# A change to a kernel

A Trainium2 kernel in raw Bass. Each change is traced through the code before it is run; then its result is given, and at the end why.

## The inputs

From the reference program:

~~~python
kernel_name = 'mk_gnn_preln_d1_gnn_r8_b86b4c'
_drawn_inputs = setup_inputs
def setup_inputs(seed: int=0):
    np.random.seed(seed)
    _w = jnp.asarray
    def _rec_inputs():
        import jax
        import jax.numpy as jnp
        _gk = jax.random.key(seed)
        x = -0.000202 + 1 * jax.random.normal(jax.random.fold_in(_gk, 1), (12500, 64), jnp.float32)
        src = jax.random.randint(jax.random.fold_in(_gk, 2), (400000,), 0, 12500, jnp.int32)
        dst = jax.random.randint(jax.random.fold_in(_gk, 3), (400000,), 0, 12500, jnp.int32)
        _o = jnp.argsort(dst, stable=True)
        src = src[_o]
        dst = dst[_o]
        return (x, src, dst)
    x, src, dst = _rec_inputs()
    def _L0_gnn_setup():
        import jax, jax.numpy as jnp
        import numpy as np
        N = 12500
        E = 150000
        D = 64
        L = 3
        key = jax.random.key(seed)
        ks = jax.random.split(key, 8)
        s = 1.0 / np.float32(np.sqrt(D))
        x = jax.random.normal(ks[0], (N, D), jnp.float32)
        edge_index = jax.random.randint(ks[1], (2, E), 0, N, dtype=jnp.int32)
        W1 = jax.random.normal(ks[2], (L, D, D), jnp.float32) * s
        b1 = jnp.zeros((L, D), jnp.float32)
        W2 = jax.random.normal(ks[3], (L, D, D), jnp.float32) * s
        b2 = jnp.zeros((L, D), jnp.float32)
        Wf = jax.random.normal(ks[4], (D, D), jnp.float32) * s
        bf = jnp.zeros((D,), jnp.float32)
        return {'x': x, 'edge_index': edge_index, 'W1': W1, 'b1': b1, 'W2': W2, 'b2': b2, 'Wf': Wf, 'bf': bf}
    _L0_gnn_all = _L0_gnn_setup()
    _L0_gnn_in = {k: v for k, v in _L0_gnn_all.items() if k in ('W1', 'b1', 'W2', 'b2', 'Wf', 'bf')}
    del _L0_gnn_all
    return {'x': x, 'src': src, 'dst': dst, 'L0_gnn_W1': _L0_gnn_in['W1'], 'L0_gnn_b1': _L0_gnn_in['b1'], 'L0_gnn_W2': _L0_gnn_in['W2'], 'L0_gnn_b2': _L0_gnn_in['b2'], 'L0_gnn_Wf': _L0_gnn_in['Wf'], 'L0_gnn_bf': _L0_gnn_in['bf']}
def setup_inputs(seed=0):
    import zlib
    import numpy as np
    out = dict(_drawn_inputs(seed))
    spreads = {'L0_gnn_b1': (0.0, 0.1), 'L0_gnn_b2': (0.0, 0.1), 'L0_gnn_bf': (0.0, 2.0)}
    factors = {'x': 119.276}
    for name, (base, spread) in spreads.items():
        noise = np.random.default_rng([zlib.crc32(name.encode()), seed]).standard_normal(out[name].shape)
        drawn = base * np.exp(spread * noise) if base else spread * noise
        out[name] = jnp.asarray(drawn.astype(out[name].dtype))
    for name, factor in factors.items():
        out[name] = (out[name] * factor).astype(out[name].dtype)
    return out
~~~

## The kernel

This version passes the check below. Parts that the changes do not touch are left out, as marked.

~~~python
from contextlib import ExitStack
import numpy as np
import concourse.bass as bass
from concourse import mybir
from concourse.alu_op_type import AluOpType as ALU
F32, F16, F8 = mybir.dt.float32, mybir.dt.float16, mybir.dt.float8e4
I32, U16, U8 = mybir.dt.int32, mybir.dt.uint16, mybir.dt.uint8
ACT = mybir.ActivationFunctionType
AX = mybir.AxisListType
ds = bass.ds
P = 128
N, D, L, E = 12500, 64, 3, 400000
KT = -(-N // P)
NP = KT * P
TAIL = N - (KT - 1) * P
GN = 4
HALF = NP // 2
HALF_T = KT // 2
HI = P // GN
LO = HALF // HI
TG = P // GN
MAIN, OVER = 128, 64
WIN = MAIN + OVER
GRAN = 16
ROWS = E // GRAN
FAN = 32
TOP = -(-ROWS // FAN)
LAST_START = ROWS - WIN // GRAN
WT = -(-KT * TG // P)
PAIRS = TG // 2
TRIO = 3
WAVE = 4
MAINS = 2 * WAVE
WKEYS = WAVE * TRIO
BATCH = 2
KINDS = 3
KEYS = KINDS * PAIRS * TRIO
NIBBLE = 16
COUNT_UNIT = 2.0 ** -9
LO_BITS = 9
PK = 100
PC = E // PK
ROUND = 12582912.0
BIG = 1 << 24
HOTS = 4
PSLOTS = 3
BUILD = KT // 2
TB = PAIRS // BATCH
IB = 2 * TB
TW = PAIRS // WAVE
IW = 2 * TW
WB = WAVE // BATCH
KEEP_LAG = 2
WITH = LO + 2
NB = 448
SBB = 4
SBC = NB * SBB
SBH = SBC // 2
SBT = SBC // P
SB = NP // SBC
CK = 7
CH = KT // CK
RING = 4
WIDE = 2
SLOT_LOADS = [len(range(s, CH, RING)) for s in range(RING)]
ORDER = [c for c in range(CH) if c % SB < SB - 1] + [SB - 1, CH - 1]
EARLY = CH - 2
EARLY_PEAKS = 2 * (SB - 1)
SCALED = 2.0 ** 10
SCALED_LIMIT = 2.0 ** 15
EPS = 1e-5
LN_SUM_TO_MEAN = 1.0 / D
def gnn_kernel(nc, x, src, dst, W1, b1, W2, b2, Wf, bf, out):
    ctx = ExitStack()
    with ctx:
        def sb(name, shape, dt):
            return ctx.enter_context(nc.sbuf_tensor(name, shape, dt))
        def sem(name):
            return ctx.enter_context(nc.semaphore(name))
        def scratch(name, shape, dt):
            return nc.dram_tensor(name, shape, dt, kind="Internal").ap()
# ... lines 82 to 90 left out
        hT = sb("hT", [P, NP], F32)
        msg = sb("msg", [P, KT, D], F32)
        parts = sb("parts", [P, KT, P], F16)
# ... lines 94 to 101 left out
        ident16 = sb("ident16", [P, P], F16)
        ones = sb("ones", [P, P], F32)
        ones16 = sb("ones16", [P, 2], F16)
        iota = sb("iota", [P, LO], F16)
        node_i = sb("node_i", [P, WT], I32)
        node = sb("node", [P, WT], F32)
        node_hi = sb("node_hi", [P, WT], F32)
        cnt = sb("cnt", [P, WT], F32)
        row = sb("row", [P, WT], F32)
        row_i = sb("row_i", [P, WT], I32)
# ... lines 112 to 119 left out
        ARENA = 95232
        arena = sb("arena", [P, ARENA], U8)
        def view(at, shape, dt, rows=P):
            size = {F32: 4, I32: 4, F16: 2, U8: 1}[dt]
            n = size * int(np.prod(shape))
            assert at % 4 == 0 and at + n <= ARENA
            v = arena[0:rows, at:at + n].bitcast(dt)
            if len(shape) == 2:
                v = v.rearrange("p (a b) -> p a b", a=shape[0])
            if len(shape) == 3:
                v = v.rearrange("p (a b c) -> p a b c", a=shape[0], b=shape[1])
            return v, at + n
        dst_t, at = view(0, [PC], I32, PK)
        src_t, at = view(at, [PC], I32, PK)
        pa, at = view(at, [PC], F32, PK)
        pb, at = view(at, [PC], F32, PK)
        pc, at = view(at, [PC], I32, PK)
        firsts, at = view(at, [ROWS // PK], I32, PK)
        first_i, at = view(at, [TOP], I32, 1)
        first_f, at = view(at, [TOP], F32, 1)
        keys, at = view(0, [4 * WT, KEYS], F16)
        win, end = view(at, [WT, WIN], I32)
        win_row, end = view(end, [WT, WIN], I32)
        win_rowf = win_row.bitcast(F32)
        fan, end = view(end, [WT, FAN], I32)
        fan_f, _ = view(at, [WT, FAN], F32)
        compare, _ = view(at, [TOP], F32)
        col_key, end = view(ARENA - 2 * KINDS * WT * 2 * P, [WT, 2 * P], F16)
        row_key, end = view(end, [WT, 2 * P], F16)
        weight, end = view(end, [WT, 2 * P], F16)
        assert end <= ARENA
        hot_c, at = view(at, [HOTS, WKEYS, WITH], F16)
        hot_r, at = view(at, [HOTS, WKEYS, P], F16)
        stage, at = view(at, [2 * TG, LO], U8)
        key_now = sb("key_now", [P, 2, KEYS, 2], F16)
# ... lines 155 to 157 left out
        row_edges, _ = view(ARENA - 2 * BUILD * IB * 2 * BATCH, [BUILD * IB, 2 * BATCH], F16)
        ring, at = view(0, [RING, CK * SBH], U8)
        spread, at = view(at, [WIDE, 2, CK * SBH], U8)
        zP, at = view(at, [SBC], F32)
        U, at = view(at, [SBC], F32, D)
        hN, at = view(at, [SBC], F32, D)
        V, at = view(at, [SBC], F32, D)
        x_t, at = view(at, [SBT, D], F32)
        out_t, at = view(at, [SBT, D], F32)
        tile_h, at = view(0, [D], F32)
        tile_agg, at = view(at, [D], F32)
        tile_x, at = view(at, [D], F32)
        tile_z, at = view(at, [D], F32)
        tile_hn, at = view(at, [D], F32)
        tile_m, at = view(at, [D], F32)
        zT_g, at = view(at, [P], F32, D)
        uT_g, at = view(at, [P], F32, D)
        hT_g, at = view(at, [P], F32, D)
        vT_g, at = view(at, [P], F32, D)
        e_dst, at = view(at, [1], I32)
        e_src, at = view(at, [1], I32)
        e_to, at = view(at, [1], I32)
        e_srcf, at = view(at, [1], F32)
        e_seen, at = view(at, [1], F32)
        e_msg, at = view(at, [D], F32)
        e_agg, at = view(at, [D], F32)
        e_diag, at = view(at, [P], F32)
        e_same, at = view(at, [P], F32)
        e_before, at = view(at, [P], F32)
        below, at = view(at, [P], F32)
        ps = ctx.enter_context(nc.psum_tensor("ps", [P, 8, 512], F32))
        s = {n: sem(n) for n in (
            "dst_loaded", "src_loaded", "x_loaded", "weights_loaded", "constants_made", "pad_made", "x_padded",
            "firsts_made", "firsts_stored", "tops_loaded", "tops_cast", "tops_spread",
            "packed_made", "packed_stored", "rows_found", "fans_gathered", "starts_found", "windows_gathered",
            "vector_chain", "variance_made", "root_made", "h0_made", "h0_stored", "h0_turned", "h0_kept", "h_zeroed",
            "keys_made", "keys_turned", "keys_kept", "keys_copied", "overs_copied", "rows_made", "hots_made", "overs_weighted", "inverses_made", "batch_multiplied", "batch_kept",
            "counts_stored_0", "counts_stored_1",
            "h_copied", "hidden0_done", "hidden0_kept", "message0_done", "message_kept",
            "peak_found", "peak_made", "peak_shared", "scale_made", "upper_made", "parts_made",
# ... lines 198 to 202 left out
            "tensor", "scalar", "vector", "loaded", "stored", "zeros_made", "agg_cleared", "below_made")}
        es = [{n: sem(f"edges_{n}_{l}") for n in (
            "dst_loaded", "src_loaded", "messages", "sums", "vector", "tensor", "added")} for l in range(L)]
        counts_loaded = [sem(f"counts_loaded_{r}") for r in range(RING)]
        counts_stored = [s["counts_stored_0"], s["counts_stored_1"]]
        chain = [0]
        def link(ins, eng):
            chain[0] += 1
            ins.then_inc(s["vector_chain"], 1)
            eng.wait_ge(s["vector_chain"], chain[0])
        passed = {e: sem(f"waits_passed_{e}") for e in ("sync", "scalar", "tensor", "gpsimd")}
        def wait_alone(eng, semaphore, value):
            eng.wait_ge(semaphore, value)
            if not isinstance(value, int):
                eng.sem_inc(passed[{"SP": "sync", "Activation": "scalar", "PE": "tensor", "Pool": "gpsimd"}[eng.engine.name]], 1)
        TILE_SIGNALS = {"tensor": [3] + [6] * (L - 1) + [4], "scalar": [2] + [4] * (L - 1) + [3],
                        "vector": [2] + [3] * (L - 1) + [3], "loaded": [16] + [32] * (L - 1) + [48],
                        "stored": [16] + [32] * (L - 1) + [16]}
        EDGE_CHUNKS = E // P
        def tiles_before(kind, l, t):
            each = TILE_SIGNALS[kind]
            return t * each[l + 1] + KT * sum(each[:l + 1])
        def general(eng, tile, edges):
            eng.wait_ge(s["verdict"], 1)
            fine = eng.value_load(good_i[0:1, 0:1], min_val=0, max_val=1)
            with eng.If(fine < 1):
                for l in range(-1, L):
                    if tile is not None:
                        with eng.Fori(0, KT - 1) as i:
                            tile(l, i)
                        tile(l, KT - 1)
                    if edges is not None and l < L - 1:
                        edges(l + 1)
        block = ctx.enter_context(nc.Block())
        @block.sync
        def _(sp):
            sp.dma_start(dst_t, dst.rearrange("(p c) -> p c", p=PK)).then_inc(s["dst_loaded"], 16)
            sp.dma_start(src_t, src.rearrange("(p c) -> p c", p=PK)).then_inc(s["src_loaded"], 16)
            weights = [(W1s[0:D], W1.rearrange("l k m -> k l m")), (W1s[D:P], W1.rearrange("l k m -> k l m")),
                       (W2s[:], W2.rearrange("l k m -> k l m")), (Wfs[:], Wf), (b1s[:], b1.rearrange("l d -> d l")),
# ... lines 243 to 259 left out
            sp.wait_ge(s["h0_made"], 1)
            sp.dma_start(h0_dram.rearrange("(k p) d -> p k d", p=P), msg[:]).then_inc(s["h0_stored"], 16)
            with sp.Fori(0, BUILD) as i:
                for u in range(2):
                    wait_alone(sp, s["batch_kept"], i * IB + (u + 1) * TB)
                    sp.dma_start(counts_dram[ds(i * 2 + u, 1)].rearrange("k g p n -> p (k g) n"),
                                 stage[:, u * TG:(u + 1) * TG, :]).then_inc(counts_stored[u], 16)
            sp.wait_ge(counts_stored[0], 16 * BUILD)
            sp.wait_ge(counts_stored[1], 16 * BUILD)
            def load_stretch(sbase, l, first):
                g = sbase + l * SB
                for c in range(CH):
                    r = c % RING
# ... lines 273 to 327 left out
            def edges(l):
                sp.wait_ge(gs["stored"], tiles_before("stored", l, 0))
                sp.wait_ge(gs["zeros_made"], 1)
                sp.dma_start(agg_dram.rearrange("(k p) d -> p k d", p=P), msg[:]).then_inc(gs["agg_cleared"], 16)
                sp.wait_ge(gs["agg_cleared"], 16 * (l + 1))
                with sp.Fori(0, EDGE_CHUNKS) as c:
                    sp.dma_start(e_dst, dst[ds(c * P, P)].unsqueeze(1)).then_inc(es[l]["dst_loaded"], 16)
                    sp.dma_start(e_src, src[ds(c * P, P)].unsqueeze(1)).then_inc(es[l]["src_loaded"], 16)
                    wait_alone(sp, es[l]["added"], c * 16 + 16)
            general(sp, tile, edges)
        @block.gpsimd
        def _(pool):
            nc.gpsimd.memset(msg[:, KT - 1, :], 0.0).then_inc(s["x_padded"], 1)
            pool.wait_ge(s["x_padded"], 1)
            pool.dma_start(msg[:, 0:KT - 1, :], x[0:(KT - 1) * P, :].rearrange("(k p) d -> p k d", p=P)).then_inc(
                s["x_loaded"], 16)
            pool.dma_start(msg[0:TAIL, KT - 1, :], x[(KT - 1) * P:N, :]).then_inc(s["x_loaded"], 16)
            nc.gpsimd.memset(pad_i[:], BIG).then_inc(s["pad_made"], 1)
            nc.gpsimd.memset(ones16[:], 1.0).then_inc(s["constants_made"], 1)
            nc.gpsimd.memset(ones[:], 1.0).then_inc(s["constants_made"], 1)
            nc.gpsimd.iota(iota[:], pattern=[[1, LO]], base=0, channel_multiplier=0,
                           allow_small_or_imprecise_dtypes=True).then_inc(s["constants_made"], 1)
            nc.gpsimd.iota(node_i[:], pattern=[[GN * P, WT]], base=0, channel_multiplier=GN).then_inc(
                s["constants_made"], 1)
            pool.wait_ge(s["constants_made"], 4)
            nc.gpsimd.affine_select(out=ident[:], in_=ones[:], compare_op=ALU.is_equal, fill=0.0, base=0,
                                    pattern=[[-1, P]], channel_multiplier=1).then_inc(s["constants_made"], 1)
            pool.wait_ge(s["constants_made"], 5)
            nc.gpsimd.tensor_copy(ident16[:], ident[:]).then_inc(s["constants_made"], 1)
            pool.wait_ge(s["constants_made"], 6)
            nc.gpsimd.memset(hT[D:P, :], 0.0).then_inc(s["h_zeroed"], 1)
            pool.wait_ge(s["h_zeroed"], 1)
            pool.wait_ge(s["rows_found"], 1)
            pool.wait_ge(s["firsts_stored"], 32)
            for t in range(WT):
                pool.indirect_dma_start(fan[:, t, :], None, firsts_dram.rearrange("(r f) -> r f", f=FAN),
                                        bass.IndirectOffsetOnAxis(ap=row_i[:, t:t + 1], axis=0)).then_inc(
                    s["fans_gathered"], 16)
            pool.wait_ge(s["starts_found"], 1)
            pool.wait_ge(s["packed_stored"], 16)
            for t in range(WT):
                pool.indirect_dma_start(win[:, t, :], None, packed_dram.rearrange("(r f) -> r f", f=GRAN),
                                        bass.IndirectOffsetOnAxis(ap=start_i[:, t:t + 1], axis=0)).then_inc(
                    s["windows_gathered"], 16)
            pool.wait_ge(s["h0_kept"], -(-KT // 4))
            pool.wait_ge(s["keys_kept"], WT)
            def copy_keys(i, u, first):
                if not first:
                    pool.wait_ge(s["hots_made"], ((i - 1) * 2 + u + 1) * TW)
                tile_keys = keys[:, ds(i * 2 + u, 1), :].rearrange("p a k -> p (a k)")
                nc.gpsimd.tensor_copy(key_now[:, u, :, :], tile_keys.unsqueeze(2).to_broadcast([P, KEYS, 2])).then_inc(
                    s["keys_copied"], 1)
                if not first:
                    pool.wait_ge(s["overs_weighted"], ((i - 1) * 2 + u + 1) * TB)
                weights = tile_keys[:, 2 * PAIRS * TRIO:].rearrange("p (b c) -> p b c", c=WKEYS)[:, :, MAINS:WKEYS]
                nc.gpsimd.tensor_copy(over_weight[:, u, :, :], weights).then_inc(s["overs_copied"], 1)
            def prepare(i, first):
                if not first:
                    pool.wait_ge(s["hidden0_done"], i)
                nc.gpsimd.tensor_copy(hS[:], hT[0:D, ds(i * 2 * P, 2 * P)]).then_inc(s["h_copied"], 1)
                for q in range(IW):
                    u, slot = q // TW, q % HOTS
                    if q % TW == 0:
                        wait_alone(pool, s["keys_copied"], i * 2 + u + 1)
                    if not first or q >= HOTS:
                        wait_alone(pool, s["batch_multiplied"], i * IB + (q - HOTS + 1) * WB)
# ... lines 394 to 422 left out
            def edges(l):
                if l == 0:
                    nc.gpsimd.affine_select(out=below, in_=ones[:], compare_op=ALU.is_gt, fill=0.0, base=0,
                                            pattern=[[-1, P]], channel_multiplier=1).then_inc(gs["below_made"], 1)
                with pool.Fori(0, EDGE_CHUNKS) as c:
                    wait_alone(pool, es[l]["dst_loaded"], c * 16 + 16)
                    pool.indirect_dma_start(e_msg, None, m_dram, bass.IndirectOffsetOnAxis(ap=e_dst, axis=0)).then_inc(
                        es[l]["messages"], 16)
                    wait_alone(pool, es[l]["src_loaded"], c * 16 + 16)
                    pool.indirect_dma_start(e_agg, None, agg_dram, bass.IndirectOffsetOnAxis(ap=e_src, axis=0)).then_inc(
                        es[l]["sums"], 16)
                    wait_alone(pool, es[l]["vector"], c * 7 + 7)
                    pool.indirect_dma_start(agg_dram, bass.IndirectOffsetOnAxis(ap=e_to, axis=0), e_agg, None,
                                            bounds_check=NP - 1, oob_is_err=False).then_inc(es[l]["added"], 16)
            general(pool, None, edges)
        @block.vector
        def _(dve):
            v = nc.vector
            dve.wait_ge(s["dst_loaded"], 16)
            v.tensor_copy(firsts, dst_t.rearrange("p (c g) -> p c g", g=GRAN)[:, :, 0]).then_inc(s["firsts_made"], 1)
            dve.wait_ge(s["src_loaded"], 16)
            link(v.tensor_scalar(pa, src_t, 1.0 / LO, -0.5 + 1.0 / 1024, ALU.mult, ALU.add), dve)
            link(v.tensor_scalar(pb, pa, ROUND, ROUND, ALU.add, ALU.subtract), dve)
            link(v.scalar_tensor_tensor(pc, pb, -float(LO), src_t, ALU.mult, ALU.add), dve)
            link(v.tensor_scalar(pa, src_t, float(HALF), HI - 0.5, ALU.is_ge, ALU.mult), dve)
            link(v.tensor_tensor(pb, pb, pa, ALU.subtract), dve)
            link(v.scalar_tensor_tensor(pa, dst_t, float(HI), pb, ALU.mult, ALU.add), dve)
            link(v.tensor_scalar(dst_t, pa, float(1 << LO_BITS), None, ALU.mult), dve)
            v.tensor_tensor(pc, dst_t, pc, ALU.bitwise_or).then_inc(s["packed_made"], 1)
            dve.wait_ge(s["constants_made"], 4)
            link(v.tensor_copy(node[:], node_i[:]), dve)
            link(v.tensor_scalar(node_hi[:], node[:], float(HI), None, ALU.mult), dve)
            dve.wait_ge(s["tops_loaded"], 16)
            v.tensor_copy(first_f, first_i).then_inc(s["tops_cast"], 1)
            dve.wait_ge(s["tops_spread"], 1)
            dve.wait_ge(s["packed_stored"], 16)
            half = TOP // 2
            tops = ps[:, 0:2, 0:half]
            comp = compare.rearrange("p (a b) -> p a b", a=2)
            for t in range(WT):
                link(v.tensor_scalar(comp, tops, node[:, t:t + 1], None, ALU.is_lt), dve)
                link(v.tensor_reduce(cnt[:, t:t + 1], comp, AX.XY, ALU.add), dve)
            link(v.tensor_scalar(row[:], cnt[:], -1.0, 0.0, ALU.add, ALU.max), dve)
            v.tensor_copy(row_i[:], row[:]).then_inc(s["rows_found"], 1)
            dve.wait_ge(s["x_loaded"], 32)
            sq = parts[:].rearrange("p k c -> p (k c)").bitcast(F32).rearrange("p (k d) -> p k d", d=D)
            mean, var, inv, tmp = (stat[:, j, :] for j in range(4))
            def wide(a):
                return a.unsqueeze(2).to_broadcast([P, KT, D])
            link(v.tensor_reduce(mean, msg[:], AX.X, ALU.add), dve)
            link(v.tensor_scalar(mean, mean, LN_SUM_TO_MEAN, None, ALU.mult), dve)
            link(v.tensor_tensor(msg[:], msg[:], wide(mean), ALU.subtract), dve)
            link(v.tensor_tensor(sq, msg[:], msg[:], ALU.mult), dve)
            link(v.tensor_reduce(var, sq, AX.X, ALU.add), dve)
            v.tensor_scalar(var, var, LN_SUM_TO_MEAN, EPS, ALU.mult, ALU.add).then_inc(s["variance_made"], 1)
            dve.wait_ge(s["root_made"], 1)
            link(v.reciprocal(inv, inv), dve)
            link(v.tensor_tensor(tmp, inv, inv, ALU.mult), dve)
            link(v.tensor_tensor(tmp, tmp, var, ALU.mult), dve)
            link(v.tensor_scalar(tmp, tmp, -0.5, 1.5, ALU.mult, ALU.add), dve)
            link(v.tensor_tensor(inv, inv, tmp, ALU.mult), dve)
            v.scalar_tensor_tensor(msg[:], msg[:], 0.0, wide(inv), ALU.max, ALU.mult).then_inc(s["h0_made"], 1)
            dve.wait_ge(s["fans_gathered"], 16 * WT)
            nodes = node[:].unsqueeze(2).to_broadcast([P, WT, FAN])
            link(v.tensor_tensor(fan_f, fan, nodes, ALU.is_lt), dve)
            link(v.tensor_reduce(cnt[:], fan_f, AX.X, ALU.add), dve)
            link(v.tensor_scalar(cnt[:], cnt[:], -1.0, 0.0, ALU.add, ALU.max), dve)
            link(v.scalar_tensor_tensor(row[:], row[:], float(FAN), cnt[:], ALU.mult, ALU.add), dve)
            v.tensor_scalar(start_i[:], row[:], float(LAST_START), None, ALU.min).then_inc(s["starts_found"], 1)
            dve.wait_ge(s["windows_gathered"], 16 * WT)
            link(v.tensor_scalar(win_row, win, LO_BITS, None, ALU.arith_shift_right), dve)
            link(v.tensor_scalar(win, win, (1 << LO_BITS) - 1, None, ALU.bitwise_and), dve)
            link(v.tensor_tensor(win_rowf, win_row, node_hi[:].unsqueeze(2).to_broadcast([P, WT, WIN]),
                                 ALU.subtract), dve)
            link(v.tensor_scalar(row_key[:, :, 0:WIN], win_rowf, float(P), -1.0, ALU.min, ALU.max), dve)
            link(v.tensor_scalar(win_rowf, win, float(1 << (LO_BITS - 1)), NIBBLE - 1.0, ALU.is_ge, ALU.mult), dve)
            link(v.tensor_scalar(weight[:, :, 0:WIN], win_rowf, 1.0, None, ALU.add), dve)
            link(v.tensor_scalar(win, win, (1 << (LO_BITS - 1)) - 1, None, ALU.bitwise_and), dve)
            link(v.tensor_copy(col_key[:, :, 0:WIN], win), dve)
            for key in (row_key, weight):
                link(v.tensor_copy(key[:, :, WIN:2 * P], key[:, :, MAIN:WIN]), dve)
            v.tensor_copy(col_key[:, :, WIN:2 * P], col_key[:, :, MAIN:WIN]).then_inc(s["keys_made"], 1)
            for t in range(WT):
                dve.wait_ge(s["keys_turned"], t + 1)
                bank = ps[:, 4 + t % 4, :].bitcast(F16).rearrange("p (a g) -> p a g", a=8)
                to = keys[:, 4 * t:4 * t + 4, :]
                for j in range(KINDS):
                    kind = to[:, :, j * PAIRS * TRIO:(j + 1) * PAIRS * TRIO].rearrange("p k (b c) -> p k b c", c=WKEYS)
                    v.tensor_copy(kind[:, :, :, 0:MAINS],
                                  bank[:, 2 * j, :].rearrange("p (k b c) -> p k b c", k=4, c=MAINS))
                    over = bank[:, 2 * j + 1, :].rearrange("p (k b pair two) -> p k b pair two", k=4, pair=WAVE, two=2)
                    v.tensor_copy(kind[0:OVER, :, :, MAINS:WKEYS], over[0:OVER, :, :, :, 0])
                    last = v.tensor_copy(kind[OVER:P, :, :, MAINS:WKEYS], over[OVER:P, :, :, :, 1])
                last.then_inc(s["keys_kept"], 1)
            dve.wait_ge(s["keys_kept"], WT)
            def hot_tile(i, first):
                def compare_keys(out, width, key):
                    v_shape = [P, WKEYS, width // 2, 2]
                    return v.tensor_tensor(
                        out.rearrange("p c (m two) -> p c m two", two=2),
                        iota[:, 0:width].rearrange("p (m two) -> p m two", two=2).unsqueeze(1).to_broadcast(v_shape),
                        key.unsqueeze(2).to_broadcast(v_shape), ALU.is_equal)
# ... lines 525 to 686 left out
            def edges(l):
                with dve.Fori(0, EDGE_CHUNKS) as c:
# ... lines 689 to 699 left out
                    dve.wait_ge(es[l]["vector"], c * 7 + 5)
                    v.scalar_tensor_tensor(e_to, e_seen, 65536.0, e_srcf, ALU.mult, ALU.add).then_inc(
                        es[l]["vector"], 1)
                    dve.wait_ge(es[l]["tensor"], c * 2 + 2)
                    dve.wait_ge(es[l]["sums"], c * 16 + 16)
                    v.tensor_tensor(e_agg, e_agg, ps[:, 7, 0:D], ALU.add).then_inc(es[l]["vector"], 1)
            general(dve, tile, edges)
        @block.scalar
        def _(act):
            a = nc.scalar
            act.wait_ge(s["variance_made"], 1)
            a.activation(stat[:, 2, :], stat[:, 1, :], ACT.Sqrt).then_inc(s["root_made"], 1)
            for n in range(-(-KT // 4)):
                w = min(4, KT - 4 * n) * P
                act.wait_ge(s["h0_turned"], n + 1)
                last = a.copy(hT[0:D, n * 4 * P:n * 4 * P + w], ps[0:D, 2 + n % 2, 0:w])
                last.then_inc(s["h0_kept"], 1)
            act.wait_ge(s["weights_loaded"], 16 * 8)
            def weight_overs(i, q):
                slot = q // WB % HOTS
                if q % TB == 0:
                    wait_alone(act, s["overs_copied"], i * 2 + q // TB + 1)
                if q % WB == 0:
                    wait_alone(act, s["rows_made"], i * IW + q // WB + 1)
                for n in range(q % WB * BATCH, (q % WB + 1) * BATCH):
                    rows = hot_r[:, slot, MAINS + n, :]
                    last = a.activation(rows, rows, ACT.Copy, scale=over_weight[:, q // TB, q // WB % TW, n:n + 1])
                last.then_inc(s["overs_weighted"], 1)
# ... lines 728 to 801 left out
            def tile(l, i):
                pe_before = tiles_before("tensor", l, i)
                relu, plain = ACT.Relu, ACT.Identity
                act.wait_ge(gs["tensor"], pe_before + 1)
                a.copy(zT_g, ps[0:D, 0, 0:P]).then_inc(gs["scalar"], 1)
                if l >= 0:
                    act.wait_ge(gs["tensor"], pe_before + 2)
                    a.activation(uT_g, ps[0:D, 1, 0:P], relu, bias=b1s[:, l:l + 1]).then_inc(gs["scalar"], 1)
                    act.wait_ge(gs["tensor"], pe_before + 3)
                    a.activation(hT_g, ps[0:D, 2, 0:P], plain, bias=b2s[:, l:l + 1]).then_inc(gs["scalar"], 1)
                if l < L - 1:
                    act.wait_ge(gs["tensor"], pe_before + (2 if l == -1 else 5))
                    a.activation(vT_g, ps[0:D, 4, 0:P], relu, bias=b1s[:, l + 1:l + 2]).then_inc(gs["scalar"], 1)
            general(act, tile, None)
        @block.tensor
        def _(pe):
            t = nc.tensor
            pe.wait_ge(s["constants_made"], 6)
            pe.wait_ge(s["tops_cast"], 1)
            half = TOP // 2
            for j in range(2):
                last = t.matmul(ps[:, j, 0:half], ones[0:1, :], first_f[:, j * half:(j + 1) * half], start=True, stop=True)
            last.then_inc(s["tops_spread"], 1)
            pe.wait_ge(s["h0_made"], 1)
            for n in range(-(-KT // 4)):
                if n >= 2:
                    pe.wait_ge(s["h0_kept"], n - 1)
                for j in range(min(4, KT - 4 * n)):
                    last = t.transpose(ps[0:D, 2 + n % 2, j * P:(j + 1) * P], msg[:, 4 * n + j, :], ident[:])
                last.then_inc(s["h0_turned"], 1)
            pe.wait_ge(s["keys_made"], 1)
            for n in range(WT):
                if n >= 4:
                    pe.wait_ge(s["keys_kept"], n - 3)
                bank = ps[:, 4 + n % 4, :].bitcast(F16).rearrange("p (a g) -> p a g", a=8)
                for j, key in enumerate((row_key, col_key, weight)):
                    for k in range(2):
                        last = t.transpose(bank[:, 2 * j + k, :], key[:, n, k * P:(k + 1) * P], ident16[:])
                last.then_inc(s["keys_turned"], 1)
            pe.wait_ge(s["weights_loaded"], 16 * 8)
            pe.wait_ge(s["h0_kept"], -(-KT // 4))
            pe.wait_ge(s["keys_kept"], WT)
            def multiply_tile(i, first):
                for q in range(IB):
                    hot, slot = q // WB % HOTS, q % PSLOTS
                    if q % WB == 0:
                        wait_alone(pe, s["hots_made"], i * IW + q // WB + 1)
                        wait_alone(pe, s["inverses_made"], i * IW + q // WB + 1)
                    wait_alone(pe, s["overs_weighted"], i * IB + q + 1)
                    if q >= PSLOTS:
                        wait_alone(pe, s["batch_kept"], i * IB + q - PSLOTS + 1)
                    elif not first:
                        before = max(k for k in range(IB) if k % PSLOTS == slot)
# ... lines 855 to 964 left out
            def edges(l):
                with pe.Fori(0, EDGE_CHUNKS) as c:
                    wait_alone(pe, es[l]["vector"], c * 7 + 2)
                    t.matmul(ps[:, 6, 0:P], ones[:], e_diag, start=True, stop=True).then_inc(es[l]["tensor"], 1)
                    wait_alone(pe, es[l]["vector"], c * 7 + 3)
                    wait_alone(pe, es[l]["messages"], c * 16 + 16)
                    t.matmul(ps[:, 7, 0:D], e_same, e_msg, start=True, stop=True).then_inc(es[l]["tensor"], 1)
            general(pe, tile, edges)
_INS = ["x", "src", "dst", "L0_gnn_W1", "L0_gnn_b1", "L0_gnn_W2", "L0_gnn_b2", "L0_gnn_Wf", "L0_gnn_bf"]
def kernel(**inputs):
# ... lines 975 to 980 left out
    for name in _INS:
        a = _np.ascontiguousarray(inputs[name])
        arrays[f"in_{name}_dram"] = a
        args.append(nc.dram_tensor(f"in_{name}_dram", a.shape, _mybir.dt.from_np(a.dtype), kind="ExternalInput").ap())
    args.append(nc.dram_tensor("out_dram", (N, D), _mybir.dt.float32, kind="ExternalOutput").ap())
# ... lines 986 to 989 left out
~~~

## The check

Each version is built for the chip and then run in the instruction-level simulator with its race detector on. The run must end, and the outputs must be finite and agree with the reference within bounds. A version can fail by a data race, a semaphore race, a deadlock, NaN or inf, wrong values, a read of memory that it has not written, or a refusal by the build. The simulator fills memory that was never written with NaN and refuses most reads of bytes that still belong to an earlier tile. The race detector takes semaphore waits and drains, with what follows from them, as order. Queue order serves between TensorE's matmuls and transposes, except in the row-tile case below; on another engine it does not order a compute instruction's write after an earlier compute instruction's read, whatever the distance. It also counts as data races, when nothing orders them, two engines on one PSUM bank and 32-partition quadrant, reads included; two matmuls from different row tiles of one tiling mode into one bank and quadrant; and two Pool instructions in which different Q7 cores both read or both write the same 16 partitions, the cores being counted from each operand's start partition. A wait on an engine's compute instruction covers its earlier compute instructions. Most reads of SBUF or PSUM bytes last written under another tensor's name are refused, padding included.

## Change 1, to the kernel above

~~~diff
--- before.py
+++ after.py
@@ -23,10 +23,11 @@
 WIN = MAIN + OVER
 GRAN = 16
 ROWS = E // GRAN
-FAN = 32
+FAN = 128
 TOP = -(-ROWS // FAN)
 LAST_START = ROWS - WIN // GRAN
 WT = -(-KT * TG // P)
+KG = 5
 PAIRS = TG // 2
 TRIO = 3
 WAVE = 4
@@ -137,13 +138,13 @@
         firsts, at = view(at, [ROWS // PK], I32, PK)
         first_i, at = view(at, [TOP], I32, 1)
         first_f, at = view(at, [TOP], F32, 1)
-        keys, at = view(0, [4 * WT, KEYS], F16)
+        keys, at = view(0, [KINDS, 4 * WT, KEYS // KINDS], F16)
         win, end = view(at, [WT, WIN], I32)
-        win_row, end = view(end, [WT, WIN], I32)
+        win_row, end = view(end, [KG, WIN], I32)
         win_rowf = win_row.bitcast(F32)
-        fan, end = view(end, [WT, FAN], I32)
-        fan_f, _ = view(at, [WT, FAN], F32)
-        compare, _ = view(at, [TOP], F32)
+        fan = hT[:, 0:WT * FAN].bitcast(I32).rearrange("p (t f) -> p t f", f=FAN)
+        compare = hT[:, 0:WT * TOP].rearrange("p (t f) -> p t f", f=TOP)
+        compare_fan = hT[:, WT * FAN:2 * WT * FAN].rearrange("p (t f) -> p t f", f=FAN)
         col_key, end = view(ARENA - 2 * KINDS * WT * 2 * P, [WT, 2 * P], F16)
         row_key, end = view(end, [WT, 2 * P], F16)
         weight, end = view(end, [WT, 2 * P], F16)
@@ -189,9 +190,10 @@
         s = {n: sem(n) for n in (
             "dst_loaded", "src_loaded", "x_loaded", "weights_loaded", "constants_made", "pad_made", "x_padded",
             "firsts_made", "firsts_stored", "tops_loaded", "tops_cast", "tops_spread",
-            "packed_made", "packed_stored", "rows_found", "fans_gathered", "starts_found", "windows_gathered",
+            "packed_made", "packed_stored", "rows_found", "fans_gathered", "starts_found",
             "vector_chain", "variance_made", "root_made", "h0_made", "h0_stored", "h0_turned", "h0_kept", "h_zeroed",
-            "keys_made", "keys_turned", "keys_kept", "keys_copied", "overs_copied", "rows_made", "hots_made", "overs_weighted", "inverses_made", "batch_multiplied", "batch_kept",
+            "quotients_made", "x_centred", "squares_made", "columns_found", "columns_kept",
+            "keys_made", "keys_turned", "mains_kept", "overs_kept", "keys_copied", "overs_copied", "rows_made", "hots_made", "overs_weighted", "inverses_made", "batch_multiplied", "batch_kept",
             "counts_stored_0", "counts_stored_1",
             "h_copied", "hidden0_done", "hidden0_kept", "message0_done", "message_kept",
             "peak_found", "peak_made", "peak_shared", "scale_made", "upper_made", "parts_made",
@@ -203,6 +205,7 @@
             "tensor", "scalar", "vector", "loaded", "stored", "zeros_made", "agg_cleared", "below_made")}
         es = [{n: sem(f"edges_{n}_{l}") for n in (
             "dst_loaded", "src_loaded", "messages", "sums", "vector", "tensor", "added")} for l in range(L)]
+        windows_gathered = [sem(f"windows_gathered_{n}") for n in range(WT // KG)]
         counts_loaded = [sem(f"counts_loaded_{r}") for r in range(RING)]
         counts_stored = [s["counts_stored_0"], s["counts_stored_1"]]
         chain = [0]
@@ -233,6 +236,12 @@
                         tile(l, KT - 1)
                     if edges is not None and l < L - 1:
                         edges(l + 1)
+        def key_bank(n):
+            banks = ps[:, 4 + 2 * (n % 2):6 + 2 * (n % 2), :].rearrange("p two n -> p (two n)").bitcast(F16).rearrange(
+                "p (two n) -> p two n", two=2)
+            return banks[:, :, 0:KINDS * P].rearrange("p two (j g) -> p two j g", g=P)
+        def key_rows(n):
+            return keys[:, :, 4 * n:4 * n + 4, :].rearrange("p j k (b c) -> p j (k b) c", c=WKEYS)
         block = ctx.enter_context(nc.Block())
         @block.sync
         def _(sp):
@@ -266,6 +275,8 @@
                                  stage[:, u * TG:(u + 1) * TG, :]).then_inc(counts_stored[u], 16)
             sp.wait_ge(counts_stored[0], 16 * BUILD)
             sp.wait_ge(counts_stored[1], 16 * BUILD)
+            sp.wait_ge(s["keys_copied"], 2 * (BUILD + 1))
+            sp.wait_ge(s["overs_copied"], 2 * (BUILD + 1))
             def load_stretch(sbase, l, first):
                 g = sbase + l * SB
                 for c in range(CH):
@@ -337,11 +348,6 @@
             general(sp, tile, edges)
         @block.gpsimd
         def _(pool):
-            nc.gpsimd.memset(msg[:, KT - 1, :], 0.0).then_inc(s["x_padded"], 1)
-            pool.wait_ge(s["x_padded"], 1)
-            pool.dma_start(msg[:, 0:KT - 1, :], x[0:(KT - 1) * P, :].rearrange("(k p) d -> p k d", p=P)).then_inc(
-                s["x_loaded"], 16)
-            pool.dma_start(msg[0:TAIL, KT - 1, :], x[(KT - 1) * P:N, :]).then_inc(s["x_loaded"], 16)
             nc.gpsimd.memset(pad_i[:], BIG).then_inc(s["pad_made"], 1)
             nc.gpsimd.memset(ones16[:], 1.0).then_inc(s["constants_made"], 1)
             nc.gpsimd.memset(ones[:], 1.0).then_inc(s["constants_made"], 1)
@@ -355,8 +361,12 @@
             pool.wait_ge(s["constants_made"], 5)
             nc.gpsimd.tensor_copy(ident16[:], ident[:]).then_inc(s["constants_made"], 1)
             pool.wait_ge(s["constants_made"], 6)
-            nc.gpsimd.memset(hT[D:P, :], 0.0).then_inc(s["h_zeroed"], 1)
-            pool.wait_ge(s["h_zeroed"], 1)
+            pool.wait_ge(s["tops_loaded"], 16)
+            nc.gpsimd.memset(msg[:, KT - 1, :], 0.0).then_inc(s["x_padded"], 1)
+            pool.wait_ge(s["x_padded"], 1)
+            pool.dma_start(msg[:, 0:KT - 1, :], x[0:(KT - 1) * P, :].rearrange("(k p) d -> p k d", p=P)).then_inc(
+                s["x_loaded"], 16)
+            pool.dma_start(msg[0:TAIL, KT - 1, :], x[(KT - 1) * P:N, :]).then_inc(s["x_loaded"], 16)
             pool.wait_ge(s["rows_found"], 1)
             pool.wait_ge(s["firsts_stored"], 32)
             for t in range(WT):
@@ -368,18 +378,23 @@
             for t in range(WT):
                 pool.indirect_dma_start(win[:, t, :], None, packed_dram.rearrange("(r f) -> r f", f=GRAN),
                                         bass.IndirectOffsetOnAxis(ap=start_i[:, t:t + 1], axis=0)).then_inc(
-                    s["windows_gathered"], 16)
+                    windows_gathered[t // KG], 16)
+            nc.gpsimd.memset(hT[D:P, :], 0.0).then_inc(s["h_zeroed"], 1)
+            pool.wait_ge(s["h_zeroed"], 1)
             pool.wait_ge(s["h0_kept"], -(-KT // 4))
-            pool.wait_ge(s["keys_kept"], WT)
+            pool.wait_ge(s["mains_kept"], WT)
+            pool.wait_ge(s["overs_kept"], WT)
             def copy_keys(i, u, first):
                 if not first:
                     pool.wait_ge(s["hots_made"], ((i - 1) * 2 + u + 1) * TW)
-                tile_keys = keys[:, ds(i * 2 + u, 1), :].rearrange("p a k -> p (a k)")
-                nc.gpsimd.tensor_copy(key_now[:, u, :, :], tile_keys.unsqueeze(2).to_broadcast([P, KEYS, 2])).then_inc(
+                tile_keys = keys[:, :, ds(i * 2 + u, 1), :].rearrange("p j a k -> p j (a k)")
+                nc.gpsimd.tensor_copy(
+                    key_now[:, u, :, :].rearrange("p (j k) two -> p j k two", j=KINDS),
+                    tile_keys.unsqueeze(3).to_broadcast([P, KINDS, KEYS // KINDS, 2])).then_inc(
                     s["keys_copied"], 1)
                 if not first:
                     pool.wait_ge(s["overs_weighted"], ((i - 1) * 2 + u + 1) * TB)
-                weights = tile_keys[:, 2 * PAIRS * TRIO:].rearrange("p (b c) -> p b c", c=WKEYS)[:, :, MAINS:WKEYS]
+                weights = tile_keys[:, 2, :].rearrange("p (b c) -> p b c", c=WKEYS)[:, :, MAINS:WKEYS]
                 nc.gpsimd.tensor_copy(over_weight[:, u, :, :], weights).then_inc(s["overs_copied"], 1)
             def prepare(i, first):
                 if not first:
@@ -440,8 +455,19 @@
             v = nc.vector
             dve.wait_ge(s["dst_loaded"], 16)
             v.tensor_copy(firsts, dst_t.rearrange("p (c g) -> p c g", g=GRAN)[:, :, 0]).then_inc(s["firsts_made"], 1)
-            dve.wait_ge(s["src_loaded"], 16)
-            link(v.tensor_scalar(pa, src_t, 1.0 / LO, -0.5 + 1.0 / 1024, ALU.mult, ALU.add), dve)
+            dve.wait_ge(s["constants_made"], 4)
+            link(v.tensor_copy(node[:], node_i[:]), dve)
+            link(v.tensor_scalar(node_hi[:], node[:], float(HI), None, ALU.mult), dve)
+            dve.wait_ge(s["tops_loaded"], 16)
+            v.tensor_copy(first_f, first_i).then_inc(s["tops_cast"], 1)
+            dve.wait_ge(s["tops_spread"], 1)
+            shape = [P, WT, TOP]
+            link(v.tensor_tensor(compare, ps[:, 0, 0:TOP].unsqueeze(1).to_broadcast(shape),
+                                 node[:].unsqueeze(2).to_broadcast(shape), ALU.is_lt), dve)
+            link(v.tensor_reduce(cnt[:], compare, AX.X, ALU.add), dve)
+            link(v.tensor_scalar(row[:], cnt[:], -1.0, 0.0, ALU.add, ALU.max), dve)
+            v.tensor_copy(row_i[:], row[:]).then_inc(s["rows_found"], 1)
+            dve.wait_ge(s["quotients_made"], 1)
             link(v.tensor_scalar(pb, pa, ROUND, ROUND, ALU.add, ALU.subtract), dve)
             link(v.scalar_tensor_tensor(pc, pb, -float(LO), src_t, ALU.mult, ALU.add), dve)
             link(v.tensor_scalar(pa, src_t, float(HALF), HI - 0.5, ALU.is_ge, ALU.mult), dve)
@@ -449,21 +475,13 @@
             link(v.scalar_tensor_tensor(pa, dst_t, float(HI), pb, ALU.mult, ALU.add), dve)
             link(v.tensor_scalar(dst_t, pa, float(1 << LO_BITS), None, ALU.mult), dve)
             v.tensor_tensor(pc, dst_t, pc, ALU.bitwise_or).then_inc(s["packed_made"], 1)
-            dve.wait_ge(s["constants_made"], 4)
-            link(v.tensor_copy(node[:], node_i[:]), dve)
-            link(v.tensor_scalar(node_hi[:], node[:], float(HI), None, ALU.mult), dve)
-            dve.wait_ge(s["tops_loaded"], 16)
-            v.tensor_copy(first_f, first_i).then_inc(s["tops_cast"], 1)
-            dve.wait_ge(s["tops_spread"], 1)
-            dve.wait_ge(s["packed_stored"], 16)
-            half = TOP // 2
-            tops = ps[:, 0:2, 0:half]
-            comp = compare.rearrange("p (a b) -> p a b", a=2)
-            for t in range(WT):
-                link(v.tensor_scalar(comp, tops, node[:, t:t + 1], None, ALU.is_lt), dve)
-                link(v.tensor_reduce(cnt[:, t:t + 1], comp, AX.XY, ALU.add), dve)
-            link(v.tensor_scalar(row[:], cnt[:], -1.0, 0.0, ALU.add, ALU.max), dve)
-            v.tensor_copy(row_i[:], row[:]).then_inc(s["rows_found"], 1)
+            dve.wait_ge(s["fans_gathered"], 16 * WT)
+            nodes = node[:].unsqueeze(2).to_broadcast([P, WT, FAN])
+            link(v.tensor_tensor(compare_fan, fan, nodes, ALU.is_lt), dve)
+            link(v.tensor_reduce(cnt[:], compare_fan, AX.X, ALU.add), dve)
+            link(v.tensor_scalar(cnt[:], cnt[:], -1.0, 0.0, ALU.add, ALU.max), dve)
+            link(v.scalar_tensor_tensor(row[:], row[:], float(FAN), cnt[:], ALU.mult, ALU.add), dve)
+            v.tensor_scalar(start_i[:], row[:], float(LAST_START), None, ALU.min).then_inc(s["starts_found"], 1)
             dve.wait_ge(s["x_loaded"], 32)
             sq = parts[:].rearrange("p k c -> p (k c)").bitcast(F32).rearrange("p (k d) -> p k d", d=D)
             mean, var, inv, tmp = (stat[:, j, :] for j in range(4))
@@ -471,8 +489,8 @@
                 return a.unsqueeze(2).to_broadcast([P, KT, D])
             link(v.tensor_reduce(mean, msg[:], AX.X, ALU.add), dve)
             link(v.tensor_scalar(mean, mean, LN_SUM_TO_MEAN, None, ALU.mult), dve)
-            link(v.tensor_tensor(msg[:], msg[:], wide(mean), ALU.subtract), dve)
-            link(v.tensor_tensor(sq, msg[:], msg[:], ALU.mult), dve)
+            v.tensor_tensor(msg[:], msg[:], wide(mean), ALU.subtract).then_inc(s["x_centred"], 1)
+            dve.wait_ge(s["squares_made"], 1)
             link(v.tensor_reduce(var, sq, AX.X, ALU.add), dve)
             v.tensor_scalar(var, var, LN_SUM_TO_MEAN, EPS, ALU.mult, ALU.add).then_inc(s["variance_made"], 1)
             dve.wait_ge(s["root_made"], 1)
@@ -482,39 +500,34 @@
             link(v.tensor_scalar(tmp, tmp, -0.5, 1.5, ALU.mult, ALU.add), dve)
             link(v.tensor_tensor(inv, inv, tmp, ALU.mult), dve)
             v.scalar_tensor_tensor(msg[:], msg[:], 0.0, wide(inv), ALU.max, ALU.mult).then_inc(s["h0_made"], 1)
-            dve.wait_ge(s["fans_gathered"], 16 * WT)
-            nodes = node[:].unsqueeze(2).to_broadcast([P, WT, FAN])
-            link(v.tensor_tensor(fan_f, fan, nodes, ALU.is_lt), dve)
-            link(v.tensor_reduce(cnt[:], fan_f, AX.X, ALU.add), dve)
-            link(v.tensor_scalar(cnt[:], cnt[:], -1.0, 0.0, ALU.add, ALU.max), dve)
-            link(v.scalar_tensor_tensor(row[:], row[:], float(FAN), cnt[:], ALU.mult, ALU.add), dve)
-            v.tensor_scalar(start_i[:], row[:], float(LAST_START), None, ALU.min).then_inc(s["starts_found"], 1)
-            dve.wait_ge(s["windows_gathered"], 16 * WT)
-            link(v.tensor_scalar(win_row, win, LO_BITS, None, ALU.arith_shift_right), dve)
-            link(v.tensor_scalar(win, win, (1 << LO_BITS) - 1, None, ALU.bitwise_and), dve)
-            link(v.tensor_tensor(win_rowf, win_row, node_hi[:].unsqueeze(2).to_broadcast([P, WT, WIN]),
-                                 ALU.subtract), dve)
-            link(v.tensor_scalar(row_key[:, :, 0:WIN], win_rowf, float(P), -1.0, ALU.min, ALU.max), dve)
-            link(v.tensor_scalar(win_rowf, win, float(1 << (LO_BITS - 1)), NIBBLE - 1.0, ALU.is_ge, ALU.mult), dve)
-            link(v.tensor_scalar(weight[:, :, 0:WIN], win_rowf, 1.0, None, ALU.add), dve)
-            link(v.tensor_scalar(win, win, (1 << (LO_BITS - 1)) - 1, None, ALU.bitwise_and), dve)
-            link(v.tensor_copy(col_key[:, :, 0:WIN], win), dve)
-            for key in (row_key, weight):
-                link(v.tensor_copy(key[:, :, WIN:2 * P], key[:, :, MAIN:WIN]), dve)
-            v.tensor_copy(col_key[:, :, WIN:2 * P], col_key[:, :, MAIN:WIN]).then_inc(s["keys_made"], 1)
-            for t in range(WT):
-                dve.wait_ge(s["keys_turned"], t + 1)
-                bank = ps[:, 4 + t % 4, :].bitcast(F16).rearrange("p (a g) -> p a g", a=8)
-                to = keys[:, 4 * t:4 * t + 4, :]
-                for j in range(KINDS):
-                    kind = to[:, :, j * PAIRS * TRIO:(j + 1) * PAIRS * TRIO].rearrange("p k (b c) -> p k b c", c=WKEYS)
-                    v.tensor_copy(kind[:, :, :, 0:MAINS],
-                                  bank[:, 2 * j, :].rearrange("p (k b c) -> p k b c", k=4, c=MAINS))
-                    over = bank[:, 2 * j + 1, :].rearrange("p (k b pair two) -> p k b pair two", k=4, pair=WAVE, two=2)
-                    v.tensor_copy(kind[0:OVER, :, :, MAINS:WKEYS], over[0:OVER, :, :, :, 0])
-                    last = v.tensor_copy(kind[OVER:P, :, :, MAINS:WKEYS], over[OVER:P, :, :, :, 1])
-                last.then_inc(s["keys_kept"], 1)
-            dve.wait_ge(s["keys_kept"], WT)
+            def make_keys(n):
+                t = slice(n * KG, (n + 1) * KG)
+                dve.wait_ge(windows_gathered[n], 16 * KG)
+                link(v.tensor_scalar(win_row, win[:, t, :], LO_BITS, None, ALU.arith_shift_right), dve)
+                link(v.tensor_scalar(win[:, t, :], win[:, t, :], (1 << LO_BITS) - 1, None, ALU.bitwise_and), dve)
+                v.tensor_scalar(weight[:, t, 0:WIN], win[:, t, :], float(1 << (LO_BITS - 1)), NIBBLE - 1.0, ALU.is_ge,
+                                ALU.mult)
+                link(v.tensor_tensor(win_rowf, win_row,
+                                     node_hi[:, t].unsqueeze(2).to_broadcast([P, KG, WIN]), ALU.subtract), dve)
+                v.tensor_scalar(win[:, t, :], win[:, t, :], (1 << (LO_BITS - 1)) - 1, None, ALU.bitwise_and).then_inc(
+                    s["columns_found"], 1)
+                link(v.tensor_scalar(weight[:, t, 0:WIN], weight[:, t, 0:WIN], 1.0, None, ALU.add), dve)
+                link(v.tensor_scalar(row_key[:, t, 0:WIN], win_rowf, float(P), -1.0, ALU.min, ALU.max), dve)
+                v.tensor_copy(row_key[:, t, WIN:2 * P], row_key[:, t, MAIN:WIN])
+                v.tensor_copy(weight[:, t, WIN:2 * P], weight[:, t, MAIN:WIN]).then_inc(s["keys_made"], 1)
+            def keep_overs(n):
+                dve.wait_ge(s["keys_turned"], n + 1)
+                over = key_bank(n)[:, 1, :, :].rearrange("p j (b pair two) -> p j b pair two", pair=WAVE, two=2)
+                to = key_rows(n)[:, :, :, MAINS:WKEYS]
+                v.tensor_copy(to[0:OVER], over[0:OVER, :, :, :, 0])
+                v.tensor_copy(to[OVER:P], over[OVER:P, :, :, :, 1]).then_inc(s["overs_kept"], 1)
+            for n in range(WT // KG):
+                make_keys(n)
+                for m in range((n - 1) * KG if n else 0, n * KG):
+                    keep_overs(m)
+            for m in range(WT - KG, WT):
+                keep_overs(m)
+            dve.wait_ge(s["overs_kept"], WT)
             def hot_tile(i, first):
                 def compare_keys(out, width, key):
                     v_shape = [P, WKEYS, width // 2, 2]
@@ -707,13 +720,32 @@
         @block.scalar
         def _(act):
             a = nc.scalar
+            act.wait_ge(s["src_loaded"], 16)
+            a.activation(pa, src_t, ACT.Copy, scale=1.0 / LO, bias=-0.5 + 1.0 / 1024).then_inc(s["quotients_made"], 1)
+            act.wait_ge(s["x_centred"], 1)
+            a.activation(parts[:].rearrange("p k c -> p (k c)").bitcast(F32).rearrange("p (k d) -> p k d", d=D), msg[:],
+                         ACT.Square).then_inc(s["squares_made"], 1)
             act.wait_ge(s["variance_made"], 1)
             a.activation(stat[:, 2, :], stat[:, 1, :], ACT.Sqrt).then_inc(s["root_made"], 1)
-            for n in range(-(-KT // 4)):
+            def keep_mains(n):
+                act.wait_ge(s["keys_turned"], n + 1)
+                a.copy(key_rows(n)[:, :, :, 0:MAINS],
+                       key_bank(n)[:, 0, :, :].rearrange("p j (b c) -> p j b c", c=MAINS)).then_inc(s["mains_kept"], 1)
+            turns = -(-KT // 4)
+            for n in range(turns):
                 w = min(4, KT - 4 * n) * P
                 act.wait_ge(s["h0_turned"], n + 1)
-                last = a.copy(hT[0:D, n * 4 * P:n * 4 * P + w], ps[0:D, 2 + n % 2, 0:w])
-                last.then_inc(s["h0_kept"], 1)
+                a.copy(hT[0:D, n * 4 * P:n * 4 * P + w], ps[0:D, 2 + n % 2, 0:w]).then_inc(s["h0_kept"], 1)
+                if n % KG == 1:
+                    m = n // KG
+                    t = slice(m * KG, (m + 1) * KG)
+                    act.wait_ge(s["columns_found"], m + 1)
+                    a.copy(col_key[:, t, 0:WIN], win[:, t, :])
+                    a.copy(col_key[:, t, WIN:2 * P], win[:, t, MAIN:WIN]).then_inc(s["columns_kept"], 1)
+                if n >= KG:
+                    keep_mains(n - KG)
+            for n in range(turns - KG, WT):
+                keep_mains(n)
             act.wait_ge(s["weights_loaded"], 16 * 8)
             def weight_overs(i, q):
                 slot = q // WB % HOTS
@@ -818,29 +850,33 @@
             t = nc.tensor
             pe.wait_ge(s["constants_made"], 6)
             pe.wait_ge(s["tops_cast"], 1)
-            half = TOP // 2
-            for j in range(2):
-                last = t.matmul(ps[:, j, 0:half], ones[0:1, :], first_f[:, j * half:(j + 1) * half], start=True, stop=True)
-            last.then_inc(s["tops_spread"], 1)
+            t.matmul(ps[:, 0, 0:TOP], ones[0:1, :], first_f, start=True, stop=True).then_inc(s["tops_spread"], 1)
             pe.wait_ge(s["h0_made"], 1)
-            for n in range(-(-KT // 4)):
+            turns = -(-KT // 4)
+            def turn_keys(n):
+                pe.wait_ge(s["keys_made"], n // KG + 1)
+                pe.wait_ge(s["columns_kept"], n // KG + 1)
+                if n >= 2:
+                    pe.wait_ge(s["mains_kept"], n - 1)
+                    pe.wait_ge(s["overs_kept"], n - 1)
+                for j, key in enumerate((row_key, col_key, weight)):
+                    for k in range(2):
+                        last = t.transpose(key_bank(n)[:, k, j, :], key[:, n, k * P:(k + 1) * P], ident16[:])
+                last.then_inc(s["keys_turned"], 1)
+            for n in range(turns):
                 if n >= 2:
                     pe.wait_ge(s["h0_kept"], n - 1)
                 for j in range(min(4, KT - 4 * n)):
                     last = t.transpose(ps[0:D, 2 + n % 2, j * P:(j + 1) * P], msg[:, 4 * n + j, :], ident[:])
                 last.then_inc(s["h0_turned"], 1)
-            pe.wait_ge(s["keys_made"], 1)
-            for n in range(WT):
-                if n >= 4:
-                    pe.wait_ge(s["keys_kept"], n - 3)
-                bank = ps[:, 4 + n % 4, :].bitcast(F16).rearrange("p (a g) -> p a g", a=8)
-                for j, key in enumerate((row_key, col_key, weight)):
-                    for k in range(2):
-                        last = t.transpose(bank[:, 2 * j + k, :], key[:, n, k * P:(k + 1) * P], ident16[:])
-                last.then_inc(s["keys_turned"], 1)
+                if n >= KG:
+                    turn_keys(n - KG)
+            for n in range(turns - KG, WT):
+                turn_keys(n)
             pe.wait_ge(s["weights_loaded"], 16 * 8)
             pe.wait_ge(s["h0_kept"], -(-KT // 4))
-            pe.wait_ge(s["keys_kept"], WT)
+            pe.wait_ge(s["mains_kept"], WT)
+            pe.wait_ge(s["overs_kept"], WT)
             def multiply_tile(i, first):
                 for q in range(IB):
                     hot, slot = q // WB % HOTS, q % PSLOTS
~~~

### Trace

1. Hunks in order.
 - Constants: FAN 32 to 128, so TOP 782 to 196; new KG = 5.
 - Views: `keys` kind-major, `win_row` five tiles, `fan`, `compare`, `compare_fan` inside `hT`.
 - Semaphores: `keys_kept` becomes `mains_kept` and `overs_kept`; `windows_gathered` becomes five; new `quotients_made`, `x_centred`, `squares_made`, `columns_found`, `columns_kept`.
 - `key_bank`: PSUM banks 4-7; `key_rows`: a view of `keys`.
 - SP: two waits of 2*(BUILD+1).
 - Pool: x load after `tops_loaded`, `hT[D:P]` memset after the window gathers, new `copy_keys` shapes.
 - DVE: search before packing, fan search before the LayerNorm, `make_keys` and `keep_overs`.
 - ACT: quotient, Square, column copies, `keep_mains`.
 - PE: one tops matmul, `turn_keys` interleaved with h0 turns.

2. Sizes. KT = 98, WT = 25, ROWS = 25000, TOP*FAN = 25088, KEYS = 144. The last top is row 195*128 = 24960, real data. `pad_i` must now cover 88 words and `firsts_dram` 25088; their declarations are left out, so their symbols cannot be read.

3. Arena bytes: dst_t 0, src_t 16000, pa 32000, pb 48000, pc 64000 to 80000, firsts to 81000, first_i to 81784, first_f to 82568. keys 0-28800, win 28800-48000, win_row 48000-51840, col_key 56832-69632, row_key to 82432, weight to 95232. All fit. `hot_c` still begins at 28800, since `at` comes from `keys`.

4. Does dropping `packed_stored` before `compare` expose pa? `compare` is now hT columns 0-4900, clear of the arena. `fan` takes 0-3200, and the Pool gathers only after `rows_found`, which follows the linked reduce. `compare_fan` is 3200-6400 on DVE behind links. Everything carries the name hT. Of 12544 columns, 6400 are used.

5. Does the late memset `hT[D:P]` hit a live fan? Pool passed `starts_found` first, and DVE raised that after the `compare_fan` reduce and after `fans_gathered` 400. ACT's `hT[0:D]` copies follow `h0_turned`, hence `h0_made`, hence the same DVE work. The memset is waited on before later Pool work, and the earlier msg memset was waited on through `x_padded`, so no two Q7 shares overlap unordered.

6. Search values. The matmul is K=1, 196 fp32 columns, one bank. `compare` reads one PSUM and one SBUF input, which is legal. It is tops < node, as before, and the reduce over X gives [P,25]. Row is at most 195; then `row*128 + cnt - 1`. This is the same last row with first < node.

7. Quotient on ACT: Copy with scale 1/196, bias -0.499. The Trainium skill (ScalarE: Activation LUTs) gives func(scale*in+bias) with one rounding. Fractions run from -0.499 to 0.496, far from a tie against errors near 4e-6. DVE lost its `src_loaded` wait, but `quotients_made` carries it. DVE's later write of pa follows the same wait.

8. Square: `x_centred` follows the in-place subtract, ACT fills `parts` as [P,98,64] fp32, and `squares_made` precedes the reduce. The final msg write is behind it too.

9. Is there a cycle in the reordered front? DVE needs `tops_loaded` before packing, and Pool needs it before loading x. Pool's `pad_made` comes earlier, DVE's `firsts_made` too. If SP waited for `packed_made` before loading tops, this would hang. Those SP lines (243 to 259) are left out. The printed lines show no such wait.

10. `make_keys(0)`: waits 80. win_row = win>>9 linked; win &= 511 linked; weight from win, unlinked; the linked subtract's wait covers it; so `win &= 255` after it has no open reader. weight += 1 reads a covered write. row_key is linked, so both tail copies are ordered, and `keys_made` on the last covers both. Next trip, win_row's last reader was the linked row_key op. Group 4 uses tiles 20-24.

11. Does ACT's read of win race with `hot_c` (28800-47808)? DVE passes `keys_turned` 25, PE passed `columns_kept` 5, so ACT is finished. col_key overlays pb and pc: `columns_found` follows the gather, which follows `packed_stored`. row_key and weight overlay firsts and first_f: `firsts_stored` 32 precedes the fans, `tops_spread` was waited on. Closed.

12. PSUM: `key_bank(0)` is banks 4 and 5, `key_bank(1)` 6 and 7. Half k=0 (mains) sits in the even bank, k=1 in the odd. ACT reads only the even, DVE only the odd. PE at n=2 needs `mains_kept` 1 and `overs_kept` 1. The Trainium skill (PSUM) makes any two engines on one bank and quadrant at once a collision; here they stay apart. Banks 2 and 3 for h0 keep their `h0_kept` guard. The 2-byte transposes have 128 contiguous outputs, aligned.

13. Shapes: `key_rows(n)` merges k (stride 48) and b (stride 12, four) to 16, giving [P,3,16,12]; mains [P,3,16,8] equal 128 columns as (k b c). Overs [64,3,16,4] take every second of 8, halves 0 and 1 as before. Kind order row, column, weight agrees. `copy_keys` keeps the j,k order of `key_now` with four dims.

14. Pipeline deadlock? turns = 25.
 - PE n=5: `turn_keys(0)` needs `keys_made` 1 and `columns_kept` 1; ACT gives the latter at n=1.
 - ACT n=5 needs `h0_turned` 6, raised before `turn_keys(0)`.
 - ACT n=11 needs `columns_found` 3; DVE reaches `make_keys(2)` after overs 0-4, needing `keys_turned` 5, from PE n=9, which needs mains 3 (ACT n=7).
 - PE n=15: `turn_keys(10)` needs columns 3 (ACT n=11) and overs 9.
 - ACT n=21 supplies columns 5; `turn_keys(20)` comes in the tail. Both tails run 20-24, and DVE ends with overs 20-24. No cycle.

15. SP's new waits for 100 copies: are that many made? The Pool loop is partly left out. `copy_keys(i, ...)` waits on quantities of i-1, the form of copying one iteration ahead; 2 + 2*49 = 100 fits that, and rows 98 and 99 exist (tile 24 writes 96-99). The ring takes bytes 0-25088. Kind 0 rows 98, 99 now lie at 9408, inside it, where formerly they lay at 28224, outside. The waits cover this new overlap.

16. Semaphores grow by ten. Integer waits on `keys_copied` have one incrementing engine.

17. Weighing: every printed hazard closes. The riskiest new access is SP's ring load over the kind-major keys, closed by `sp.wait_ge(s["keys_copied"], 2 * (BUILD + 1))` and its overs twin. What remains is the unseen order of SP's tops load and the unseen copy count. A pass is forecast.

Verdict before the run: it passes the check (chance of passing: 82 in 100).

### Result

The version passed the check.

## Why change 1 passed

A near version failed with a data race:

~~~text
PsumBankConflict: PSUM bank conflict (core 0): DVE READ(ps) and the earlier Activation READ(ps) both use PSUM bank 4, partitions 0-31, and nothing orders them: the earlier instruction is Activation instruction #12 and engine DVE is only synchronized with Activation instructions through #9.
Prior Instruction I-3165 : ACT TensorCopy wait:S[keys_turned]>=1 out=[dt.float16@arena_set:[[47616, 128], [4800, 3], [12, 16], [1, 8]]] in=[dt.float16@ps_set+4096:[[8192, 128], [256, 3], [1, 128]]]  update:S[mains_kept]++1
[cut]
~~~

From that version to this one (the hunks that bear on the fault; 2 others are left out):

~~~diff
--- before.py
+++ after.py
@@ -238,5 +238,7 @@
                         edges(l + 1)
         def key_bank(n):
-            return ps[:, 4 + n % 4, 0:KINDS * P].bitcast(F16).rearrange("p (j two g) -> p j two g", two=2, g=P)
+            banks = ps[:, 4 + 2 * (n % 2):6 + 2 * (n % 2), :].rearrange("p two n -> p (two n)").bitcast(F16).rearrange(
+                "p (two n) -> p two n", two=2)
+            return banks[:, :, 0:KINDS * P].rearrange("p two (j g) -> p two j g", g=P)
         def key_rows(n):
             return keys[:, :, 4 * n:4 * n + 4, :].rearrange("p j k (b c) -> p j (k b) c", c=WKEYS)
@@ -500,19 +504,19 @@
                 t = slice(n * KG, (n + 1) * KG)
                 dve.wait_ge(windows_gathered[n], 16 * KG)
-                link(v.tensor_scalar(win_row[:, t, :], win[:, t, :], LO_BITS, None, ALU.arith_shift_right), dve)
+                link(v.tensor_scalar(win_row, win[:, t, :], LO_BITS, None, ALU.arith_shift_right), dve)
                 link(v.tensor_scalar(win[:, t, :], win[:, t, :], (1 << LO_BITS) - 1, None, ALU.bitwise_and), dve)
                 v.tensor_scalar(weight[:, t, 0:WIN], win[:, t, :], float(1 << (LO_BITS - 1)), NIBBLE - 1.0, ALU.is_ge,
                                 ALU.mult)
-                link(v.tensor_tensor(win_rowf[:, t, :], win_row[:, t, :],
+                link(v.tensor_tensor(win_rowf, win_row,
                                      node_hi[:, t].unsqueeze(2).to_broadcast([P, KG, WIN]), ALU.subtract), dve)
                 v.tensor_scalar(win[:, t, :], win[:, t, :], (1 << (LO_BITS - 1)) - 1, None, ALU.bitwise_and).then_inc(
                     s["columns_found"], 1)
                 link(v.tensor_scalar(weight[:, t, 0:WIN], weight[:, t, 0:WIN], 1.0, None, ALU.add), dve)
-                link(v.tensor_scalar(row_key[:, t, 0:WIN], win_rowf[:, t, :], float(P), -1.0, ALU.min, ALU.max), dve)
+                link(v.tensor_scalar(row_key[:, t, 0:WIN], win_rowf, float(P), -1.0, ALU.min, ALU.max), dve)
                 v.tensor_copy(row_key[:, t, WIN:2 * P], row_key[:, t, MAIN:WIN])
                 v.tensor_copy(weight[:, t, WIN:2 * P], weight[:, t, MAIN:WIN]).then_inc(s["keys_made"], 1)
             def keep_overs(n):
                 dve.wait_ge(s["keys_turned"], n + 1)
-                over = key_bank(n)[:, :, 1, :].rearrange("p j (b pair two) -> p j b pair two", pair=WAVE, two=2)
+                over = key_bank(n)[:, 1, :, :].rearrange("p j (b pair two) -> p j b pair two", pair=WAVE, two=2)
                 to = key_rows(n)[:, :, :, MAINS:WKEYS]
                 v.tensor_copy(to[0:OVER], over[0:OVER, :, :, :, 0])
@@ -727,5 +731,5 @@
                 act.wait_ge(s["keys_turned"], n + 1)
                 a.copy(key_rows(n)[:, :, :, 0:MAINS],
-                       key_bank(n)[:, :, 0, :].rearrange("p j (b c) -> p j b c", c=MAINS)).then_inc(s["mains_kept"], 1)
+                       key_bank(n)[:, 0, :, :].rearrange("p j (b c) -> p j b c", c=MAINS)).then_inc(s["mains_kept"], 1)
             turns = -(-KT // 4)
             for n in range(turns):
@@ -853,10 +857,10 @@
                 pe.wait_ge(s["keys_made"], n // KG + 1)
                 pe.wait_ge(s["columns_kept"], n // KG + 1)
-                if n >= 4:
-                    pe.wait_ge(s["mains_kept"], n - 3)
-                    pe.wait_ge(s["overs_kept"], n - 3)
+                if n >= 2:
+                    pe.wait_ge(s["mains_kept"], n - 1)
+                    pe.wait_ge(s["overs_kept"], n - 1)
                 for j, key in enumerate((row_key, col_key, weight)):
                     for k in range(2):
-                        last = t.transpose(key_bank(n)[:, j, k, :], key[:, n, k * P:(k + 1) * P], ident16[:])
+                        last = t.transpose(key_bank(n)[:, k, j, :], key[:, n, k * P:(k + 1) * P], ident16[:])
                 last.then_inc(s["keys_turned"], 1)
             for n in range(turns):
~~~

`keep_mains` (Activation) and `keep_overs` (DVE) both start on `keys_turned` n+1, and nothing orders one against the other. They are safe only if they never share a PSUM bank and quadrant.

The passing `key_bank` takes the pair `4 + 2 * (n % 2):6 + 2 * (n % 2)` and puts the half index outermost. The 384 fp16 values of k=0 lie in bank 4 or 6, and those of k=1 in 5 or 7. Activation reads `key_bank(n)[:, 0, :, :]` and DVE reads `key_bank(n)[:, 1, :, :]`.

The near version used `4 + n % 4` for both halves. Its message names an Activation read at `ps_set+4096`: fp16 element 4096 is byte 8192, the start of bank 4, after `keys_turned` >= 1, so tile 0. The DVE partner is cut; it is likely the read in `keep_overs(0)`.

The rule is in the check's text and in the message. The Trainium skill's PSUM page agrees: two engines reading one bank and quadrant at once collide.

Having two pairs instead of four banks makes tile n reuse the banks of tile n-2. The waits `mains_kept` and `overs_kept` at n - 1, from n = 2, guard that reuse. Keeping `n - 3` with two pairs would leave it unguarded (not run).

On a chip. No chip run of this version is shown, and a pass in the simulator leaves that open.

The trace in hindsight. The forecast was right. Step 12 decided it: mains in the even bank, overs in the odd one, and reuse guarded at n=2 by one `mains_kept` and one `overs_kept`. Recounted and holding: TOP 196, the arena offsets to 95232, 100 key copies, ring end 25088, kind 0 row 98 at byte 9408, ten more semaphores net, and the trips of step 14.

Step 17 ranked the ring load over `keys` as the riskiest access. The printed hunks do not show whether the near version had those SP waits, and its message names only the bank conflict, so it does not test that ranking.

Step 9 (SP order before the tops load), step 15 (copy count) and the padding remark of step 2 rested on left-out lines. The pass settles them for the simulator only.

To carry over. When the draining of one PSUM tile is split between Activation and DVE under the same wait, check that their reads fall in different banks or quadrants, and that the producer's reuse waits match the new number of buffers.
